# A change to a kernel

A Trainium2 kernel in raw Bass. Each change is traced through the code before it is run; then its result is given, and at the end why.

## The inputs

From the reference program:

~~~python
kernel_name = 'mk_decoder_preln_d2_seqx_r8_96b17c'
~~~

The reference program's inputs, by name, type and shape:

~~~text
x: float32 [4, 512, 128]
ctx_1024: float32 [4, 32, 128]
mask_1xSxS2_ff0: float32 [1, 512, 32]
mask_BxS2_bf0: bool [4, 32]
L0_attn_W_in: float32 [128, 4096]
L0_attn_b_in: float32 [4096]
L0_attn_W_out: float32 [1024, 128]
L0_attn_b_out: float32 [128]
L0_xattn_kernel_q: float32 [1, 1, 128, 128]
L0_xattn_kernel_k: float32 [1, 1, 128, 128]
L0_xattn_kernel_v: float32 [1, 1, 128, 128]
L0_xattn_bias_q: float32 [128]
L0_xattn_bias_k: float32 [128]
L0_xattn_bias_v: float32 [128]
L0_ffn_q_w: float32 [128, 128]
L0_ffn_q_b: float32 [128]
L0_ffn_k_w: float32 [128, 64]
L0_ffn_k_b: float32 [64]
L0_ffn_v_w: float32 [128, 64]
L0_ffn_v_b: float32 [64]
L0_ffn_o_w: float32 [128, 128]
L0_ffn_o_b: float32 [128]
L0_ffn_router_w: float32 [128, 8]
L0_ffn_router_b: float32 [8]
L0_ffn_w1: float32 [8, 128, 256]
L0_ffn_b1: float32 [8, 256]
L0_ffn_w2: float32 [8, 256, 128]
L0_ffn_b2: float32 [8, 128]
L1_attn_wq: float32 [128, 1024]
L1_attn_wk: float32 [128, 1024]
L1_attn_wv: float32 [128, 1024]
L1_attn_wo: float32 [1024, 128]
L1_attn_q_norm_w: float32 [1024]
L1_attn_k_norm_w: float32 [1024]
L1_xattn_Wq: float32 [128, 128]
L1_xattn_bq: float32 [128]
L1_xattn_Wkv: float32 [128, 256]
L1_xattn_bkv: float32 [256]
L1_xattn_Wout: float32 [128, 128]
L1_xattn_bout: float32 [128]
L1_ffn_w_gate: float32 [352, 128]
L1_ffn_w_up: float32 [352, 128]
L1_ffn_w_down: float32 [128, 352]
~~~

## The kernel

This version passes the check below. Parts that the changes do not touch are left out, as marked.

~~~python
from contextlib import ExitStack
import numpy as np
import concourse.bass as bass
from concourse import mybir
P = 128
B = 4
S = 512
QT = S // P
CK = 32
BANK = 512
BANKS = 8
H0, E0 = 16, 64
# ... lines 13 to 15 left out
HC, KPH, HDC = 16, 4, 8
GROUPS = HC // 4
# ... lines 18 to 27 left out
FI = 352
FCH = [(0, 128), (128, 128), (256, 96)]
BLK = 16
# ... lines 31 to 65 left out
def window_bias():
    slopes = (2.0 ** (-8.0 / HD1)) ** np.arange(HD1)
    out = np.zeros((3, P, HD1, P), np.float32)
    for kind, off in enumerate((0, 16, 80)):
# ... lines 70 to 97 left out
def out_key(v):
    return ("out0b", B - 1) if v >= EARLY else ("out0", v // PAIRS)
# ... lines 100 to 111 left out
def weighted_values_job(u, pool):
    return [(("PV", u), 1, [("h_done", u + 1)], pool)]
# ... lines 114 to 117 left out
def psum_jobs():
    jobs = []
    for b in range(B):
        jobs += ln_job(0, b, "A")
    jobs += [(("tb", 0), 1, [("bias_cols", 1)], "A")]
    def project_pair(u):
        return [(("K", u), 1, [("k_sb", u + 1), ("ksq", u + 1)], "A"), (("Q", u), 1, [("mq_scaled", u + 1), ("qsq", u + 1)], "A")]
    def project_values_and_gates(u):
        return [(("V", u), 1, [("v_sb", u + 1)], "A"), (("G", u), 1, [("g_sb", u + 1)], "A")]
    def query_norms(u):
        return [(("q2", u), 1, [("q2_sb", u + 1)], "A")]
    def key_norms(u):
        return [(("k2", u), 1, [("k2_sb", u + 1)], "A")]
    def scores(u, half):
        return [(("S", u, c), 1, [("guarded", 8 * u + c + 1)], "A") for c in range(4 * half, 4 * half + 4)]
    jobs += project_pair(0) + project_values_and_gates(0) + query_norms(0) + key_norms(0)
    for u in range(UNITS):
# ... lines 135 to 142 left out
        if u >= 1:
            jobs += weighted_values_job(u - 1, "PV" if u + 1 < UNITS else "cV4")
            jobs += row_sums_job(u - 1, "A" if u + 1 < UNITS else "cP")
        if after_batch(u, 3) is not None:
            jobs += ln_job(1, after_batch(u, 3), "A")
        if after_batch(u, 5) is not None:
            jobs += cross_queries_job(after_batch(u, 5), "A")
        if after_batch(u, 7) is not None:
            jobs += cross_scores_job(after_batch(u, 7), "A")
        if after_batch(u, 10) is not None:
            jobs += cross_out_job(after_batch(u, 10), "A")
        if after_batch(u, 13) is not None:
            jobs += ln_job(2, after_batch(u, 13), "A")
        if u == 4:
            jobs += [(("tb", 1), 1, [("bias_cols", 2)], "A"), (("xmask", 0), 1, [("mask_sb", 1)], "A"),
                     (("ctxT", 0), 1, [("ctxT_sb", 1)], "A")]
        if u == 6:
            jobs += [(("xk", 0), 1, [("xk_sb", 1)], "A"), (("xv", 0), 1, [("xv_sum", 1)], "A")]
        if u == 28:
            jobs += [(("tb", 2), 1, [("expand_cols", 1)], "A")]
        if u in (29, 30):
            jobs += [(("cQK", u - 29), 2, [("c_v32", 2 * (u - 29) + 2)], "A")]
        if u + 2 < UNITS:
            jobs += query_norms(u + 2) + key_norms(u + 2)
        if u >= 2 and (u - 2) % PAIRS == 0:
            b = (u - 2) // PAIRS
            jobs += [(("out0", b), 1, [("x_new", stream_no(0, b))] if b < B - 1 else [("x_part", 1)], "out0")]
# ... lines 170 to 183 left out
def stage_c_jobs():
    jobs = []
    def values_of(b):
        return [(("cV", b), 1, [("c_v", b + 1)], "cS")]
    def prepare(w):
        return (values_of(w // GROUPS) if w % GROUPS == 0 else []) + [(("cQK", w), 2, [("c_v32", 2 * w + 2)], "cP")]
    def maxima(n, j):
        return [(("cS", n, j), 1, [("c_max", 2 * n + j + 1)], "cS")]
    for n in range(CSTEPS + 20):
        if n < CSTEPS:
            jobs += maxima(n, 0)
        if 0 <= n - CLAG < CSTEPS:
            jobs += [(("cP", n - CLAG), 2, [("c_exp", n - CLAG + 1)], "cP")]
# ... lines 197 to 200 left out
        if at_window(n, 9) is not None:
            w = at_window(n, 9)
            folded = [("fold_bias", w - 3)] if w in BIAS_WINDOWS else [("folded_up", w - 7)] if w in UP_WINDOWS else []
            jobs += [(("cM", w), 1, [("c_qm", w + 1)] + folded, "cS")]
        if at_window(n, 14) is not None:
            jobs += [(("cV4", at_window(n, 14)), 1, [("c_aos", at_window(n, 14) + 1)], "cV4")]
        if at_window(n, 23) is not None:
            jobs += [(("cA", at_window(n, 23)), 1, [("c_ao", at_window(n, 23) + 1)], "cS")]
        if at_batch(n, 25) is not None:
            jobs += [(("cT", at_batch(n, 25)), 1, [("c_aot", at_batch(n, 25) + 1)], "cP")]
        if n == FOLD["turn"]:
            jobs += [(("foT", 0), 1, [("fold_turned", 1)], "cS")]
        if n == FOLD["router"]:
            jobs += [(("for", 0), 1, [("fold_router", 2)], "cS")]
        if at_batch(n, 27) is not None:
            jobs += [(("rt", at_batch(n, 27)), 1, [("r_logits", at_batch(n, 27) + 1)], "cS")]
        if n == TAIL["scores2"]:
            jobs += cross_scores_job(2, "cP")
        if n == TAIL["values0"]:
            jobs += values_of(0)
        if n == TAIL["sums31"]:
            jobs += weighted_values_job(UNITS - 1, "cV4") + row_sums_job(UNITS - 1, "cP")
        if n == TAIL["out2"]:
            jobs += cross_out_job(2, "cS")
        if n == TAIL["pieces"]:
            jobs += [(out_key(EARLY), 1, [("x_new", stream_no(0, 3))], "cS")]
        if n == TAIL["turn22"]:
            jobs += ln_job(2, 2, "cP")
        if n == TAIL["turn13"]:
            jobs += ln_job(1, 3, "cP")
        if n == TAIL["queries3"]:
            jobs += cross_queries_job(3, "cP")
        if n == TAIL["scores3"]:
            jobs += cross_scores_job(3, "cP")
        if n == TAIL["out3"]:
            jobs += cross_out_job(3, "cS")
        if n == TAIL["turn23"]:
            jobs += ln_job(2, 3, "cP")
# ... lines 239 to 243 left out
    for i in range(B * NE):
# ... lines 245 to 254 left out
        if b and e == 5:
            jobs += norm_jobs(b - 1, "all")
# ... lines 257 to 263 left out
def stage_d_jobs():
    jobs = [(("yt", 0, m), 1, [("xqk", m + 1)], "D") for m in range(2)]
    steps = B * len(TILES1)
    def start(n):
        b, ti = divmod(n, len(TILES1))
        out = []
        if ti == 0:
            for h in range(HD1):
                out += [(("dM", b, h), 1, [(("d_q", "d_k")[h % 2], HD1 // 2 * b + h // 2 + 1)], "D")]
            if b + 1 < B:
                out += [(("yt", b + 1, m), 1, [("xqk", 2 * (b + 1) + m + 1)], "D") for m in range(2)]
        return out + [(("dS", n), 2, [("d_biased", n + 1)], "D"), (("dV", n), 2, [("d_v", n + 1)], "D")]
    def finish(n):
        b, ti = divmod(n, len(TILES1))
        return [(("dO", b), 1, [("d_ot", b + 1)], "DO")] if ti == 0 else []
    def turn_out(b):
        return [(("out1", b), 1, [("x_new", 3 * B + b + 1)], "D")]
    jobs += start(0) + ln_job(3, B - 1, "D") + norm_jobs(B - 1, "D") + start(1)
    for n in range(steps):
        if n + 2 < steps:
# ... lines 284 to 288 left out
        if n >= 9 and (n - 4) % len(TILES1) == 0:
            jobs += ln_job(4, n // len(TILES1) - 1, "D")
        jobs += [(("dT", n), 2, [("d_pt", n + 1)], "D")]
    return jobs + finish(steps - 1) + turn_out(B - 1)
def stage_e_jobs():
    jobs = [(("eK", 0), 1, [("e_k", 1)])]
    jobs += [(("eV", b), 1, [("e_v4", b + 1)]) for b in range(B)]
    jobs += [(("ln", 4, B - 1), 1, [("xt_ready", 5 * B)])]
    jobs += [(("eQ", b), 1, [("e_q", b + 1)]) for b in range(B)]
    steps = B * QT
    def scores(n):
        return [(("eS", n), 1, [("e_biased", n + 1)])]
    def values(b):
        return [(("eO", b), 1, [("e_o", b + 1)])]
    def project_out(b):
        return [(("eX", b), 1, [("x_new", 4 * B + b + 1)])]
    def turn_quantized(b):
        return [(("fX", b), 1, [("f_x", b + 1)])]
    for n in range(4):
        jobs += scores(n)
    for n in range(steps):
        b, t = divmod(n, QT)
        if n + 4 < steps:
            jobs += scores(n + 4)
        jobs += [(("eT", n), 1, [("e_pt", n + 1)])]
        if t == 0 and b:
            jobs += values(b - 1)
        if t == 1 and b:
            jobs += project_out(b - 1)
        if t == 0 and b >= 2:
# ... lines 319 to 338 stand in the diff
    for key, size, read, *pool in jobs:
        name = pool[0] if pool else "all"
        at[name] += -at[name] % size
        k = POOLS[name][at[name] % len(POOLS[name])]
        waits = {}
        for j in range(k, k + size):
            for sem_name, value in user[j]:
                waits[sem_name] = max(waits.get(sem_name, 0), value)
            user[j] = read
        fulls[k] += 1
        placed[key] = (k, size, fulls[k], waits)
        at[name] += size
    return placed
def decoder_kernel(nc, a, out):
    places, n_consts = constant_places()
    placed = place_jobs(psum_jobs())
    with ExitStack() as ctx:
        def sb(name, shape, dt=F32):
            return ctx.enter_context(nc.sbuf_tensor(name, shape, dt))
        sems = {}
        def sem(name):
            if name not in sems:
                sems[name] = ctx.enter_context(nc.semaphore(name))
            return sems[name]
        PS = ctx.enter_context(nc.psum_tensor("PS", [P, BANKS, BANK], F32))
        full_sem = [ctx.enter_context(nc.semaphore(f"bank_full{k}")) for k in range(BANKS)]
        def bank(key):
            k, size = placed[key][:2]
            return PS[:, k, :] if size == 1 else PS[:, k:k + size, :]
        def full(eng, key):
            k, _, value, _ = placed[key]
            eng.wait_ge(full_sem[k], value)
# ... lines 371 to 374 left out
        ident = const("ident")
        identb = sb("identb", [P, P], BF16)
        X = sb("X", [P, B, QT, P])
# ... lines 378 to 392 left out
        for name, rows in (("L0_xattn_bias_q", 1), ("L0_xattn_bias_k", 1), ("L0_ffn_o_b", 1),
# ... lines 394 to 396 left out
            n += rows
# ... lines 398 to 417 left out
        QKROW = sb("QKROW", [1, 2 * GROUPS, P])
# ... lines 419 to 431 left out
        D, at = carve(0, [2, QT, 2, S])
# ... lines 433 to 473 left out
        for name, n in (("gate", 3 * P), ("up", 3 * P), ("down", FI)):
# ... lines 475 to 494 left out
        for shape in ([4, 32], [FI], [FI], [FI]):
# ... lines 496 to 521 left out
        WGU = flat_kvg[:, 2304:2304 + 2 * FI].rearrange("p (i n) -> p i n", i=2)
        WD = Wout[:, 0:3, :]
# ... lines 524 to 560 left out
        X_SCRATCH = []
        for at2 in (scores_at, at):
            scratch = []
            for shape in ([4, 2 * FI // BLK], [2 * FI], [2 * FI], [2 * FI]):
                t, at2 = carve(at2, shape)
                scratch.append(t)
            X_SCRATCH.append(scratch)
# ... lines 568 to 570 left out
        SG, at = carve(at, [2, 2, FI])
        HF, at = carve(at, [2, FI])
        HQ, at = carve(at, [2, 2, FI])
        HQT, at = carve(at, [2, 2, 3 * P])
        for name in ("d_weights_in", "bias_in", "e_weights_in", "gram_turned", "gram", "zy", "ss", "r_log",
                     "r_rms", "ym", "xqk", "d_q", "d_k", "d_biased", "d_v", "d_max", "d_exp", "d_norm", "d_pt",
                     "d_ot", "d_summed", "folded_weights", "folded_values", "folded_scores", "e_k", "e_v4", "e_vx", "e_kx", "e_ctx4", "e_q", "e_biased", "e_shift", "e_max",
                     "f_rounded", "f_added", "e_exp", "e_rc", "e_p", "e_pt", "e_o", "xb4", "mask_bias",
                     "f_weights_in", "f_wq", "f_w", "f_yq", "f_x", "f_silu", "f_h", "f_hq", "f_ht", "x_final"):
# ... lines 580 to 598 left out
        def turn_biases(pe, begin, done):
            pe.wait_ge(sem("expand_rows_in"), 16 * 48)
            o = begin(("tb", 2))
            for i in range(2 * GROUPS):
                mm = pe.transpose(o[:, i:i + 1], QKROW[:, i, :], ident[0:1, 0:1])
# ... lines 604 to 819 left out
        def scalar_c(act, rstd, xt_out, tail):
            def out_copy(w):
# ... lines 822 to 826 left out
                act.copy(AOS[:, w % 2], bank(("cV4", w))).then_inc(sem("c_aos"), 1)
            for n in range(CSTEPS + 21):
                m = n - CLAG
                if 0 <= m < CSTEPS:
# ... lines 831 to 833 left out
                    act.activation(PT[m % PT_SLOTS], bank(("cP", m)), ACT.Exp, scale=0.5).then_inc(sem("c_exp"), 1)
                if at_batch(n, 26) is not None:
                    b = at_batch(n, 26)
                    full(act, ("cT", b))
                    act.copy(XT[:, b], bank(("cT", b))).then_inc(sem("c_aot"), 1)
# ... lines 839 to 850 left out
            for m in range(2):
                full(act, ("gg", m))
                act.copy(GM[:, m, :], bank(("gg", m))[:, 0:P]).then_inc(sem("gram"), 1)
            for half in range(2):
                full(act, ("gn", half))
                act.copy(NVO1[:, 512 * half:512 * half + 512], bank(("gn", half))).then_inc(sem("folded_values"), 1)
            for b in range(B):
                full(act, ("rc", b))
                act.copy(CT[0:NE, b], bank(("rc", b))[0:NE, :]).then_inc(sem("r_ct"), 1)
            act.wait_ge(sem("fold_bias"), 4)
            for i in range(B * NE):
# ... lines 862 to 866 left out
                if i == 1:
                    for half in range(2):
                        full(act, ("gm", half))
                        act.copy(MQK1[:, 512 * half:512 * half + 512], bank(("gm", half))).then_inc(sem("folded_scores"), 1)
# ... lines 871 to 878 left out
            for i in range(2):
                full(act, ("fW", i))
                act.copy(WGU[:, i, :], bank(("fW", i))[:, 0:FI]).then_inc(sem("f_w"), 1)
            full(act, ("fW", 2))
            act.copy(WD[:, 0:2, :].rearrange("p c d -> p (c d)"), bank(("fW", 2))[:, 0:2 * P])
            act.copy(WD[0:96, 2, :], bank(("fW", 2))[0:96, 2 * P:3 * P]).then_inc(sem("f_w"), 1)
        def expand_weights(dve, link):
# ... lines 886 to 889 left out
            for side, src in enumerate((QW.rearrange("p (h c) -> p h c", c=HDC)[:, :, 0:KPH],
                                        KW.rearrange("p (h c) -> p h c", c=KPH))):
                dst = WX[:, side].rearrange("p g (j r) -> p (g j) r", r=32)[:, :, 0:6 * KPH]
                dve.tensor_copy(dst.rearrange("p h (t c) -> p h t c", c=KPH),
                                src.unsqueeze(2).to_broadcast([P, HC, 6, KPH])).then_inc(sem("expanded"), 1)
        def vector_c(dve, link, stats, normalize, tail):
# ... lines 896 to 912 left out
                dve.tensor_reduce(NMX[:, w % 2, t, h:h + 1], bank(("cS", n, j)), AX.X, ALU.max,
                                  negate=True).then_inc(sem("c_max"), 1)
            def split_maxima(w):
# ... lines 916 to 920 left out
                dve.tensor_tensor(part[2], RMX, part[1], ALU.subtract).then_inc(sem("c_tmx"), 1)
# ... lines 922 to 947 left out
            def router_logits(b):
                full(dve, ("rt", b))
                dve.wait_ge(sem("fold_router"), 1)
                dve.tensor_tensor(LOGITS[:, b * QT:(b + 1) * QT, :],
                                  bank(("rt", b))[:, 0:QT * NE].rearrange("p (n e) -> p n e", e=NE),
                                  RBF.unsqueeze(1).to_broadcast([P, QT, NE]), ALU.add).then_inc(sem("r_logits"), 1)
            for n in range(CSTEPS + 21):
# ... lines 955 to 959 left out
                if n == FOLD["turn"]:
                    dve.wait_ge(sem("x_new"), stream_no(0, B - 1))
                    c = NCOL["L0_ffn_o_b"]
                    dve.tensor_scalar(OBB, const("ones"), BN[:, c:c + 1], None, ALU.mult).then_inc(sem("fold_ones"), 1)
# ... lines 964 to 986 left out
            dve.tensor_tensor(LG, LOGITS, bc(TOKEN["max"]), ALU.subtract).then_inc(sem("r_shift"), 1)
# ... lines 988 to 1006 left out
            dve.tensor_tensor(CMB, WG, bc(TOKEN["weight_inv"]), ALU.mult).then_inc(sem("r_comb"), 1)
# ... lines 1008 to 1017 left out
            for i in range(B * NE):
# ... lines 1019 to 1038 left out
                dve.tensor_tensor(TMP[:, i % 2].rearrange("p (t d) -> p t d", t=QT),
                                  bank(("h2", i)).rearrange("p (t d) -> p t d", t=QT),
                                  CMB[:, b * QT:(b + 1) * QT, e].unsqueeze(2).to_broadcast([P, QT, P]),
                                  ALU.mult).then_inc(sem("weighed"), 1)
                if e == NE - 1:
                    dve.wait_ge(sem("summed"), i + 1)
                    dve.wait_ge(sem("xy"), b + 1)
                    dve.scalar_tensor_tensor(out=X[:, b], in0=ACC[:, b % 2].rearrange("p (t d) -> p t d", t=QT),
                                             scalar=0.3, in1=X[:, b], op0=ALU.mult, op1=ALU.add).then_inc(sem("x_new"), 1)
        def stack(pool, w):
# ... lines 1049 to 1053 left out
            pool.tensor_tensor(R1, V32, HI, ALU.subtract).then_inc(sem("c_rest"), 1)
# ... lines 1055 to 1061 left out
            pool.tensor_tensor(STK[:, w % 4], R1, MID, ALU.subtract).then_inc(sem("c_stack"), 1)
            if w + 1 < WINS:
                pool.wait_ge(sem("c_stack"), w + 1)
        def pool_c(pool):
            for w in range(2, WINS):
                stack(pool, w)
                if 4 <= w < 4 + B:
                    b = w - 4
                    pool.wait_ge(sem("ln_y"), norm_no(2, b))
                    pool.tensor_tensor(X[:, b], X[:, b], Y[:, b], ALU.add).then_inc(sem("xy"), 1)
# ... lines 1072 to 1172 left out
        def scalar_d(act, rstd, xt_out):
            act.preload_act_table_set("natural_log_exp_and_others")
            rstd(3, B - 1)
            def turn_y(b):
                for m in range(2):
                    full(act, ("yt", b, m))
                    act.copy(XQK[:, b % 2, m], bank(("yt", b, m))).then_inc(sem("xqk"), 1)
            def start(n):
                b, ti = divmod(n, len(TILES1))
                if ti == 0:
                    for h in range(1, HD1, 2):
                        full(act, ("dM", b, h))
                        act.copy(QT1[:, h], bank(("dM", b, h))).then_inc(sem("d_k"), 1)
# ... lines 1186 to 1198 left out
            def sum_out(b):
# ... lines 1200 to 1202 left out
                act.copy(OT1, bank(("dO", b))).then_inc(sem("d_ot"), 1)
# ... lines 1204 to 1224 left out
        def squared_norms(dve, b):
            for m in range(2):
# ... lines 1227 to 1229 left out
                dve.tensor_tensor(ZY[:, m], Y[:, b], bank(("z", b, m)).rearrange("p (t d) -> p t d", t=QT),
                                  ALU.mult).then_inc(sem("zy"), 1)
            dve.wait_ge(sem("zy"), 2 * b + 2)
            dve.tensor_reduce(SS[:, b], ZY, AX.X, ALU.add).then_inc(sem("ss"), 1)
        def vector_d(dve, link, stats, normalize, add_to_stream):
# ... lines 1235 to 1241 left out
            def scale_y(b):
                dve.wait_ge(sem("r_rms"), b + 1)
                for m in range(2):
                    if b:
                        full(dve, ("yt", b - 1, m))
                    dve.tensor_tensor(YM[:, m], Y[:, b], RMS[:, b, m].unsqueeze(2).to_broadcast([P, QT, P]),
                                      ALU.mult).then_inc(sem("ym"), 1)
            def start(n):
# ... lines 1250 to 1262 left out
                dve.scalar_tensor_tensor(out=SM[0:nq, n % 3].rearrange("p h c -> p (h c)"),
                                         in0=bank(("dS", n))[0:nq].rearrange("p k c -> p (k c)"), scalar=SCALE1,
                                         in1=BM[0:nq, kind].rearrange("p h c -> p (h c)"),
                                         op0=ALU.mult, op1=ALU.add).then_inc(sem("d_biased"), 1)
                dve.wait_ge(sem("d_biased"), n + 1)
                dve.tensor_reduce(NM1[0:nq, n % 3], SM[0:nq, n % 3], AX.X, ALU.max, negate=True).then_inc(sem("d_max"), 1)
# ... lines 1269 to 1272 left out
            def weights(n):
# ... lines 1274 to 1276 left out
                dve.tensor_tensor(SM[0:nq, n % 3], SM[0:nq, n % 3],
                                  RC1[0:nq, n % 3].unsqueeze(2).to_broadcast([nq, HD1, P]), ALU.mult).then_inc(sem("d_norm"), 1)
# ... lines 1279 to 1295 left out
        def tensor_e(pe, begin, done, ln_turn):
# ... lines 1297 to 1308 left out
            def turn_quantized(b):
                pe.wait_ge(sem("f_yq"), b + 1)
                o = begin(("fX", b))
                for t in range(QT):
                    mm = pe.transpose(o[:, t * P:(t + 1) * P], YQ[:, b % 2, t, :], ident)
                done(mm, ("fX", b))
# ... lines 1315 to 1336 left out
            for n in range(STEPS):
# ... lines 1338 to 1343 left out
                for g in range(4):
                    mm = pe.transpose(o[:, g * P:(g + 1) * P], p[:, g * P:(g + 1) * P], ident)
# ... lines 1346 to 1353 left out
            gate_and_up(pe, begin, done, 0)
# ... lines 1355 to 1357 left out
        def scalar_e(act, rstd, xt_out):
# ... lines 1359 to 1369 left out
            def turned(n):
                b, t = divmod(n, QT)
                full(act, ("eT", n))
                act.copy(PTE[:, b % 2, :, t * P:(t + 1) * P], bank(("eT", n)).rearrange("p (g q) -> p g q", g=4)
                         ).then_inc(sem("e_pt"), 1)
            def out_copy(b):
                full(act, ("eO", b))
                act.copy(OTE[:, b % 2], bank(("eO", b))).then_inc(sem("e_o"), 1)
            for n in range(STEPS + 3):
# ... lines 1379 to 1392 left out
                if t == 3 and b >= 2:
                    quantized_out(act, b - 2)
            out_copy(B - 1)
            quantized_out(act, B - 2)
        def quantized_out(act, b):
            full(act, ("fX", b))
            act.copy(XQT[:, b], bank(("fX", b))).then_inc(sem("f_x"), 1)
        def vector_e(dve, link, stats, normalize, add_to_stream):
            stats(4, B - 1)
            link(dve.tensor_copy(MB[:].rearrange("p b j -> p (b j)"), MK8[:]))
            dve.tensor_scalar(MB[:], MB[:], -3e38, 10.0, ALU.mult, ALU.mult).then_inc(sem("mask_bias"), 1)
            dve.tensor_copy(CT4.rearrange("p b (r j) -> p b r j", r=4),
                            CTXT[:].rearrange("p (b j) -> p b j", b=B).unsqueeze(2).to_broadcast([P, B, 4, CK])
# ... lines 1406 to 1408 left out
            for b in range(B):
                dve.tensor_tensor(KX[:, b], KTX[:, b].unsqueeze(1).to_broadcast([P, HX, CK]),
                                  const("xhead").unsqueeze(2).to_broadcast([P, HX, CK]), ALU.mult).then_inc(sem("e_kx"), 1)
# ... lines 1412 to 1414 left out
            def values(b):
                dve.wait_ge(sem("e_v4"), b + 1)
                dve.tensor_tensor(VX[:, b], V4[:, b].unsqueeze(1).to_broadcast([P, 4, P]),
                                  const("vhead").rearrange("p (g c) -> p g c", g=4), ALU.mult).then_inc(sem("e_vx"), 1)
            dve.wait_ge(sem("mask_bias"), 1)
            def shift(n):
# ... lines 1421 to 1426 left out
                dve.scalar_tensor_tensor(out=SE[:, n % 3], in0=bank(("eS", n)).rearrange("p (h j) -> p h j", h=HX),
                                         scalar=SCALEX, in1=MB[:, b].unsqueeze(1).to_broadcast([P, HX, CK]),
                                         op0=ALU.mult, op1=ALU.add).then_inc(sem("e_biased"), 1)
                dve.wait_ge(sem("e_biased"), n + 1)
                dve.tensor_reduce(NME[:, n % 2], SE[:, n % 3], AX.X, ALU.max).then_inc(sem("e_max"), 1)
            def sums(n):
# ... lines 1433 to 1435 left out
                link(dve.tensor_reduce(SUE[:, n % 3], PE1[:, n % 5], AX.X, ALU.add))
# ... lines 1437 to 1454 left out
            hidden(dve, link, 0, None)
# ... lines 1456 to 1458 left out
        def quantize_y(dve, link, b, last=0):
            dve.wait_ge(sem("ln_y"), norm_no(5, b))
            if b:
                dve.wait_ge(sem("f_yq"), b)
            if b >= 2:
                full(dve, ("fX", b - 2))
            quantize(dve, link, X_SCRATCH[1], P, Y[:, b].rearrange("p t d -> p (t d)"), S, YQ[:, b % 2].rearrange("p t d -> p (t d)"), "f_yq", last)
        def pool_e(pool):
            pool.wait_ge(sem("e_weights_in"), 16 * 6)
            def add_bias(b):
                pool.wait_ge(sem("ln_y"), norm_no(4, b))
                pool.tensor_tensor(X[:, b], X[:, b], EW["bias_out"].unsqueeze(1).to_broadcast([P, QT, P]),
                                   ALU.add).then_inc(sem("xb4"), 1)
            for b in range(B - 1):
                add_bias(b)
            def normalized(n):
                pool.wait_ge(sem("e_rc"), n + 1)
                pool.tensor_tensor(PE1[:, n % 5], PE1[:, n % 5], RCE[:, n % 3].unsqueeze(2).to_broadcast([P, HX, CK]),
                                   ALU.mult).then_inc(sem("e_p"), 1)
            for n in range(STEPS + 2):
                if n < STEPS:
                    pool.wait_ge(sem("e_max"), n + 1)
                    pool.tensor_tensor(SE[:, n % 3], SE[:, n % 3], NME[:, n % 2].unsqueeze(2).to_broadcast([P, HX, CK]),
                                       ALU.subtract).then_inc(sem("e_shift"), 1)
                if n >= 2:
# ... lines 1484 to 1490 stand in the diff
                pool.wait_ge(sem("f_rounded"), n + 1)
                if n >= 2:
                    full(pool, ("fT", n - 2))
                scales = scratch[0][:, 1, 0:2 * FI // BLK].unsqueeze(2).to_broadcast([P, 2 * FI // BLK, BLK])
# ... lines 1495 to 1501 stand in the diff
            by = lambda t: t[r, 0:n].rearrange("p (k i) -> p k i", i=BLK)
            wide = lambda t: t.unsqueeze(2).to_broadcast([rows, blocks, BLK])
            v = src.rearrange("p (k i) -> p k i", i=BLK)
            A, M, T = (t[r, 0:n] for t in scratch[1:4])
            link(dve.tensor_reduce(amax, v, AX.X, ALU.max, apply_absolute_value=True))
            if last:
                dve.wait_ge(sem("f_hq"), last)
            link(dve.tensor_scalar(sc, amax, float(np.float32(1 / 6)), 1e-12, ALU.mult, ALU.max))
# ... lines 1510 to 1515 stand in the diff
            if dst is None:
                added.then_inc(sem(name), 1)
                return
            link(added)
            link(dve.tensor_tensor(T, T, M, ALU.subtract))
            dve.tensor_tensor(dst.rearrange("p (k i) -> p k i", i=BLK), by(scratch[3]), wide(sc), ALU.mult
                              ).then_inc(sem(name), 1)
        STEPSF = B * QT // 2
        def gate_and_up(pe, begin, done, n):
            b, t = divmod(2 * n, QT)
            pe.wait_ge(sem("f_x"), b + 1)
            for i, key in enumerate(("fG", "fU")):
                o = begin((key, n))
# ... lines 1529 to 1575 stand in the diff
                if n == 0:
# ... lines 1577 to 1608 stand in the diff
                if b == 1:
                    sp.dma_start(C[:], a["consts"]).then_inc(sem("consts_in"), 16)
                sp.dma_start(X[:, b], a["x"][b].rearrange("(t p) d -> p t d", p=P)).then_inc(sem(f"x_in{b}"), 16)
            b_in = a["L0_attn_b_in"].rearrange("(r e) -> r e", e=E0)
            for half in range(2):
                sp.dma_start(BROW[:, half * 64:half * 64 + 64], b_in).then_inc(sem("rows_in"), 16)
            w_in = a["L0_attn_W_in"].rearrange("d (h k e) -> d k h e", k=4, e=E0)
            for heads, name in ((slice(0, 2), "win_first_in"), (slice(2, H0), "win_in")):
                if name == "win_in":
                    sp.dma_start(BV[:], a["L0_attn_b_in"].rearrange("(h k e) -> h k e", k=4, e=E0)[:, 2, :]
                                 .partition_broadcast(P)).then_inc(sem("bv_in"), 16)
                sp.dma_start(WQ[:, 0, heads], w_in[:, 0, heads]).then_inc(sem(name), 16)
                for kind in range(3):
                    sp.dma_start(WKVG[:, kind, heads], w_in[:, kind + 1, heads]).then_inc(sem(name), 16)
            sp.dma_start(Bout[:], a["L0_attn_b_out"].partition_broadcast(P)).then_inc(sem("bcast_in"), 16)
            sp.dma_start(Wout[:], a["L0_attn_W_out"].rearrange("(c p) d -> p c d", p=P)).then_inc(sem("bcast_in"), 16)
            for name in NCOL:
                src = a[name]
                src = src.rearrange("e (c f) -> (e c) f", f=P) if name == "L0_ffn_b1" else src.rearrange("(r f) -> r f", f=P)
                sp.dma_start(NROW[NCOL[name]:NCOL[name] + src.shape[0], :], src).then_inc(sem("cols_in"), 16)
            for i, name in enumerate(("kernel_q", "kernel_k", "kernel_v")):
                sp.dma_start(XK[:, i, :], a["L0_xattn_" + name][0, 0]).then_inc(sem("xw_in"), 16)
            sp.dma_start(BXV[:], a["L0_xattn_bias_v"].partition_broadcast(P)).then_inc(sem("xw_in"), 16)
            sp.dma_start(CTX[:], a["ctx_1024"].rearrange("b s d -> (b s) d")).then_inc(sem("xw_in"), 16)
            for b in range(B):
                sp.dma_start(MSK[:, :, b * CK:(b + 1) * CK],
                             a["mask_1xSxS2_ff0"][0].rearrange("(t p) s -> p t s", p=P)).then_inc(sem("xw_in"), 16)
            for t, src in ((QW, a["L0_ffn_q_w"]), (KW, a["L0_ffn_k_w"]), (VW, a["L0_ffn_v_w"]), (OW, a["L0_ffn_o_w"]),
# ... lines 1637 to 1640 left out
                sp.dma_start(t[:], src).then_inc(sem("cw_in"), 16)
            sp.wait_ge(sem("row_set"), 2)
            for t in range(6):
                for side, src in enumerate((a["L0_ffn_q_b"].rearrange("(o g j c) -> o g j c", o=1, g=GROUPS, j=4)[:, :, :, 0:KPH],
                                            a["L0_ffn_k_b"].rearrange("(o g j c) -> o g j c", o=1, g=GROUPS, j=4))):
                    for g in range(GROUPS):
                        dst = QKROW[:, side * GROUPS + g, :].rearrange("o (j r) -> o j r", j=4)[:, :, t * KPH:(t + 1) * KPH]
                        sp.dma_start(dst, src[:, g]).then_inc(sem("expand_rows_in"), 16)
            sp.wait_ge(sem("g_sb"), UNITS)
            sp.wait_ge(sem("q_stack"), UNITS)
            for t, src in ((WQK1[0], a["L1_attn_wq"]), (WQK1[1], a["L1_attn_wk"]), (WV1, a["L1_attn_wv"]),
                           (WO1, a["L1_attn_wo"].rearrange("(h p) d -> p h d", p=P))):
                sp.dma_start(t, src).then_inc(sem("d_weights_in"), 16)
            sp.dma_start(MK8[:], a["mask_BxS2_bf0"].rearrange("b s -> (b s)").partition_broadcast(P)
                         ).then_inc(sem("d_weights_in"), 16)
            sp.wait_ge(sem("x_new"), stream_no(0, B - 1))
            for name in ("gate", "up"):
                w = a["L1_ffn_w_" + name]
                for c, (r0, n) in enumerate(FCH):
                    sp.dma_start(FW[name][0:n, c * P:(c + 1) * P], w[r0:r0 + n, :]).then_inc(sem("f_weights_in"), 16)
            sp.dma_start(FW["down"], a["L1_ffn_w_down"]).then_inc(sem("f_weights_in"), 16)
            sp.wait_ge(sem("weighed"), B * NE)
            sp.wait_ge(sem("x_new"), 3 * B)
            sp.dma_start(BM, a["window_bias"].rearrange("p (k h c) -> p k h c", k=3, h=HD1)
                         ).then_inc(sem("bias_in"), 16)
            wkv = a["L1_xattn_Wkv"]
            for name, src in (("q", a["L1_xattn_Wq"]), ("k", wkv[:, 0:P]), ("v", wkv[:, P:2 * P]),
                              ("out", a["L1_xattn_Wout"]), ("bias_v", a["L1_xattn_bkv"][P:2 * P].partition_broadcast(P)),
# ... lines 1669 to 1675 stand in the diff
        def _(pe):
            order = iter(placed)
            def begin(key):
                assert next(order) == key, key
                for name, value in placed[key][3].items():
                    pe.wait_ge(sem(name), value)
                return bank(key)
            def done(mm, key):
                mm.then_inc(full_sem[placed[key][0]], 1)
            def transposes(key, src):
                o = begin(key)
                for t in range(QT):
                    mm = pe.transpose(o[:, t * P:(t + 1) * P], src[:, t, :], ident)
                done(mm, key)
            def ln_turn(k, b):
                pe.wait_ge(sem("ln_y"), norm_no(k, b))
                transposes(("ln", k, b), Y[:, b])
            def wpair(p, kind):
                return WKVG[:, kind, 2 * p:2 * p + 2, :].rearrange("p h e -> p (h e)")
            def project_pair(u):
                b, p = divmod(u, PAIRS)
                o = begin(("K", u))
                done(pe.matmul(o, wpair(p, 0), XT[:, b], start=True, stop=True), ("K", u))
# ... lines 1699 to 1736 left out
            def weighted_values(u):
                pe.wait_ge(sem("v_sb"), u + 1)
                o = begin(("PV", u))
                for kt in range(QT):
                    if kt % 2 == 0:
                        pe.wait_ge(sem("w_ready"), 2 * u + kt // 2 + 1)
                    for hd in range(2):
                        mm = pe.matmul(o[hd * 64:hd * 64 + 64, :], VA[:, u % 3, kt, hd * 64:hd * 64 + 64],
                                       D[:, u % 2, kt, hd, :], start=kt == 0, stop=kt == QT - 1)
                done(mm, ("PV", u))
# ... lines 1747 to 1784 left out
            def turn_constants():
                pe.wait_ge(sem("cols_in"), 16 * len(NCOL))
                o = begin(("tb", 1))
                done(pe.transpose(o[:, 0:N_COLS], NROW[0:N_COLS, :], ident[0:N_COLS, 0:N_COLS]), ("tb", 1))
# ... lines 1789 to 1791 left out
                done(pe.transpose(o[:, 0:P], CTX[:], ident), ("ctxT", 0))
# ... lines 1793 to 1803 left out
            done(pe.transpose(o[:, 0:64], BROW[:], ident[0:64, 0:64]), ("tb", 0))
# ... lines 1805 to 1881 left out
        def _(act):
# ... lines 1883 to 1887 left out
            def xt_out(k, b):
                full(act, ("ln", k, b))
                act.copy(XT[:, b], bank(("ln", k, b))).then_inc(sem("xt_ready"), 1)
            def chunk(u, half):
                return D[:, u % 2, 2 * half:2 * half + 2].rearrange("p k h q -> p (k h q)")
# ... lines 1893 to 1895 left out
            def weights(u):
# ... lines 1897 to 1902 left out
                between(u)
# ... lines 1904 to 1913 left out
            def between(u):
                if after_batch(u, 1) is not None:
                    rstd(1, after_batch(u, 1))
                if after_batch(u, 3) is not None:
                    xt_out(1, after_batch(u, 3))
                if after_batch(u, 5) is not None:
                    cross_queries_out(after_batch(u, 5))
                if after_batch(u, 7) is not None:
                    cross_scores_out(after_batch(u, 7))
                if after_batch(u, 11) is not None:
                    rstd(2, after_batch(u, 11))
                if after_batch(u, 13) is not None:
                    xt_out(2, after_batch(u, 13))
                if u == 4:
                    full(act, ("xmask", 0))
                    act.copy(MT, bank(("xmask", 0))).then_inc(sem("mask_sb"), 1)
                    full(act, ("ctxT", 0))
                    act.copy(CTXT[:], bank(("ctxT", 0))[:, 0:P]).then_inc(sem("ctxT_sb"), 1)
                if u == 6:
                    full(act, ("xk", 0))
                    act.wait_ge(sem("bias_cols"), 2)
                    c = NCOL["L0_xattn_bias_k"]
                    act.activation(xkT, bank(("xk", 0))[:, 0:P], ACT.Relu, bias=BN[:, c:c + 1]).then_inc(sem("xk_sb"), 1)
                if u in (29, 30):
                    heads_out(act, u - 29)
# ... lines 1939 to 1981 left out
        def _(dve):
            steps = [0]
            def link(ins):
                steps[0] += 1
                ins.then_inc(sem("dve_chain"), 1)
                dve.wait_ge(sem("dve_chain"), steps[0])
# ... lines 1988 to 2011 left out
            def evacuate_pair(u):
# ... lines 2013 to 2020 left out
                dve.scalar_tensor_tensor(out=KSQ, in0=bank(("K", u)), scalar=BKP[:, p:p + 1], in1=SK[:, u % 2, :],
                                         op0=ALU.add, op1=ALU.mult).then_inc(sem("ksq"), 1)
                dve.wait_ge(sem("mq_scaled"), u + 1)
                dve.scalar_tensor_tensor(out=QSQ, in0=bank(("Q", u)), scalar=BQP[:, p:p + 1], in1=MQ[:, u % 2, :],
                                         op0=ALU.add, op1=ALU.mult).then_inc(sem("qsq"), 1)
            def evacuate_values(u):
                p = u % PAIRS
                full(dve, ("V", u))
                dve.tensor_tensor(VA[:, u % 3], bank(("V", u)).rearrange("p (k e) -> p k e", k=QT),
                                  BV[:, 2 * p:2 * p + 2, :].rearrange("p h e -> p (h e)").unsqueeze(1)
                                  .to_broadcast([P, QT, P]), ALU.add).then_inc(sem("v_sb"), 1)
            def query_norms(u):
# ... lines 2033 to 2035 left out
                dve.tensor_scalar(QX, bank(("q2", u)), -0.5, None, ALU.mult).then_inc(sem("q2_sb"), 1)
# ... lines 2037 to 2055 left out
                dve.tensor_scalar(D[:, u % 2, kt, hd, :], bank(("S", u, c)), K2[:, u % 2, kt, hd:hd + 1], 1e-30,
                                  ALU.add, ALU.max).then_inc(sem("guarded"), 1)
            def gated(u):
# ... lines 2059 to 2065 left out
                dve.tensor_tensor(HT[:, u % 3, :], bank(("PV", u)), GR, ALU.mult).then_inc(sem("h_done"), 1)
# ... lines 2067 to 2083 left out
            dve.tensor_copy(identb[:], ident).then_inc(sem("identb_ready"), 1)
# ... lines 2085 to 2094 left out
            dve.tensor_scalar(PIECES[:], const("ones"), const("is_piece"), None, ALU.mult).then_inc(sem("pieces_set"), 1)
# ... lines 2096 to 2174 left out
        def _(pool):
# ... lines 2176 to 2179 left out
            def sum_weights(u):
# ... lines 2181 to 2183 left out
                pool.tensor_tensor(WSUM[:, u % 2], D[:, u % 2, 0], D[:, u % 2, 1], ALU.add).then_inc(sem("w_paired"), 1)
# ... lines 2185 to 2187 left out
                pool.tensor_tensor(WPAIR, D[:, u % 2, 2], D[:, u % 2, 3], ALU.add).then_inc(sem("w_paired"), 1)
                pool.wait_ge(sem("w_paired"), 2 * u + 2)
                pool.tensor_tensor(WSUM[:, u % 2], WSUM[:, u % 2], WPAIR, ALU.add).then_inc(sem("w_summed"), 1)
            def split_norms(u):
# ... lines 2192 to 2194 left out
                pool.tensor_scalar(HIQ, QX, const("piece_drops_high"), 0.0, ALU.mult, ALU.add).then_inc(sem("q_high"), 1)
# ... lines 2196 to 2198 left out
                pool.tensor_tensor(R1Q, QX, HIQ, ALU.subtract).then_inc(sem("q_rest"), 1)
                pool.wait_ge(sem("q_rest"), u + 1)
                pool.tensor_scalar(MIDQ, R1Q, const("piece_drops_mid"), 0.0, ALU.mult, ALU.add).then_inc(sem("q_mid"), 1)
# ... lines 2202 to 2204 left out
                pool.tensor_tensor(STKQ[:, u % 2], R1Q, MIDQ, ALU.subtract).then_inc(sem("q_stack"), 1)
            def scale_gates(u):
# ... lines 2207 to 2210 left out
                pool.tensor_tensor(GR, GA[:, u % 3, :], RR, ALU.mult).then_inc(sem("gr"), 1)
# ... lines 2212 to 2252 left out
~~~

## The check

Each version is built for the chip and then run in the instruction-level simulator with its race detector on. The run must end, and the outputs must be finite and agree with the reference within bounds. A version can fail by a data race, a semaphore race, a deadlock, NaN or inf, wrong values, a read of memory that it has not written, or a refusal by the build. The simulator fills memory that was never written with NaN and refuses most reads of bytes that still belong to an earlier tile.

## Change 1, to the kernel above

~~~diff
--- before.py
+++ after.py
@@ -319,20 +319,22 @@
             jobs += turn_quantized(b - 2)
     return jobs + gate_and_up_jobs(0) + values(B - 1) + project_out(B - 1) + turn_quantized(B - 2)
 def gate_and_up_jobs(n):
-    return [(("fG", n), 2, [("f_silu", n + 1)]), (("fU", n), 2, [("f_h", n + 1)])]
+    return [(("fG", n), 2, [("f_silu", n + 1)], "fG"), (("fU", n), 2, [("f_h", n + 1)], "fU")]
 def stage_f_jobs():
-    jobs = []
-    steps = B * QT // 2
-    for n in range(steps):
-        if n == 4:
-            jobs += [(("fX", B - 1), 1, [("f_x", B)])]
-        if n + 1 < steps:
-            jobs += gate_and_up_jobs(n + 1)
-        if n:
-            jobs += [(("fD", n - 1), 1, [("x_final", n)])]
-        jobs += [(("fT", n), 2, [("f_ht", n + 1)])]
-    return jobs + [(("fD", steps - 1), 1, [("x_final", steps)])]
-POOLS = {"all": range(BANKS), "D": range(0, 6), "DO": range(6, 8), "A": range(0, 6), "PV": range(6, 7), "out0": range(7, 8), "cS": range(0, 3), "cV4": range(3, 4), "cP": range(4, 8)}
+    jobs = gate_and_up_jobs(1)
+    last = B * QT // 2 - 1
+    for n in range(last + 1):
+        if n == QUANTIZED_AT:
+            jobs += [(("fX", B - 1), 1, [("f_x", B)], "fG")]
+        if n + 2 <= last:
+            jobs += gate_and_up_jobs(n + 2)
+        if n < last:
+            jobs += [(("fT", n), 2, [("f_ht", n + 1)], "fT")]
+        else:
+            jobs += [(("fL", j), 1, [("f_ht", last + 1 + j)], "fT") for j in range(2)]
+    return jobs
+QUANTIZED_AT = 4
+POOLS = {"fG": range(2, 4), "fU": range(4, 8), "fT": range(0, 2), "all": range(BANKS), "D": range(0, 6), "DO": range(6, 8), "A": range(0, 6), "PV": range(6, 7), "out0": range(7, 8), "cS": range(0, 3), "cV4": range(3, 4), "cP": range(4, 8)}
 def place_jobs(jobs):
     at = {name: 0 for name in POOLS}
     fulls, user, placed = [0] * BANKS, [[]] * BANKS, {}
@@ -1484,7 +1486,7 @@
                     normalized(n - 2)
                 if n == 6:
                     add_bias(B - 1)
-            for n in range(STEPSF):
+            for n in range(STEPSF - 1):
                 scratch = X_SCRATCH[n % 2]
                 pool.wait_ge(sem("f_added"), n + 1)
                 pool.tensor_tensor(scratch[3], scratch[3], scratch[2], ALU.subtract).then_inc(sem("f_rounded"), 1)
@@ -1495,7 +1497,7 @@
                 by = lambda t: t.rearrange("p (k i) -> p k i", i=BLK)
                 pool.tensor_tensor(by(HQ[:, n % 2].rearrange("p t n -> p (t n)")), by(scratch[3]), scales, ALU.mult
                                    ).then_inc(sem("f_hq"), 1)
-        def quantize(dve, link, scratch, rows, src, n, dst, name, last=0):
+        def quantize(dve, link, scratch, rows, src, n, dst, name, last=0, between=None):
             blocks = n // BLK
             r = slice(0, rows)
             amax, sc, rc = (scratch[0][r, k, 0:blocks] for k in range(3))
@@ -1510,6 +1512,8 @@
             link(dve.reciprocal(rc, sc))
             link(dve.scalar_tensor_tensor(out=by(scratch[1]), in0=v, scalar=1.0 - 2.0 ** -24, in1=wide(rc),
                                           op0=ALU.mult, op1=ALU.mult))
+            if between:
+                between()
             link(dve.tensor_scalar(M.bitcast(U32), A.bitcast(U32), 0x7F800000, None, ALU.bitwise_and))
             link(dve.tensor_scalar(M, M, 1.0, 3.0 * 2.0 ** 21, ALU.max, ALU.mult))
             added = dve.tensor_tensor(T, A, M, ALU.add)
@@ -1529,47 +1533,63 @@
                 for j in range(2):
                     mm = pe.matmul(o[:, j, 0:FI], XQT[:, b, (t + j) * P:(t + j + 1) * P], WGU[:, i, :], start=True, stop=True)
                 done(mm, (key, n))
+        def sum_of(n):
+            return bank(("fU", n))[:, :, FI:FI + P]
         def tensor_f(pe, begin, done):
-            def down(n):
-                pe.wait_ge(sem("f_ht"), n + 1)
-                o = begin(("fD", n))
-                for j in range(2):
+            last = STEPSF - 1
+            def down(n, halves=(0, 1)):
+                if n >= 2:
+                    pe.wait_ge(sem("x_final"), n - 1)
+                for j in halves:
+                    pe.wait_ge(sem("f_ht"), n + 1 + (j if n == last else 0))
                     for c, (r0, k) in enumerate(FCH):
-                        mm = pe.matmul(o[:, j * P:(j + 1) * P], HQT[0:k, n % 2, j, c * P:(c + 1) * P], WD[0:k, c, :],
+                        mm = pe.matmul(sum_of(n)[:, j, :], HQT[0:k, n % 2, j, c * P:(c + 1) * P], WD[0:k, c, :],
                                        start=c == 0, stop=c == 2)
-                done(mm, ("fD", n))
+                    if n == last or j == 1:
+                        mm.then_inc(sem("f_d"), 1)
+            def turn_half(o, n, j):
+                for c, (r0, k) in enumerate(FCH):
+                    mm = pe.transpose(o[0:k, c * P:(c + 1) * P], HQ[:, n % 2, j, r0:r0 + k], ident)
+                return mm
+            gate_and_up(pe, begin, done, 1)
             for n in range(STEPSF):
-                if n == 4:
+                if n == QUANTIZED_AT:
                     pe.wait_ge(sem("f_yq"), B)
                     o = begin(("fX", B - 1))
                     for t in range(QT):
                         mm = pe.transpose(o[:, t * P:(t + 1) * P], YQ[:, (B - 1) % 2, t, :], ident)
                     done(mm, ("fX", B - 1))
-                if n + 1 < STEPSF:
-                    gate_and_up(pe, begin, done, n + 1)
+                if n + 2 < STEPSF:
+                    gate_and_up(pe, begin, done, n + 2)
                 if n:
                     down(n - 1)
-                pe.wait_ge(sem("f_hq"), n + 1)
-                o = begin(("fT", n))
-                for j in range(2):
-                    for c, (r0, k) in enumerate(FCH):
-                        mm = pe.transpose(o[0:k, j, c * P:(c + 1) * P], HQ[:, n % 2, j, r0:r0 + k], ident)
-                done(mm, ("fT", n))
-            down(STEPSF - 1)
+                if n < last:
+                    pe.wait_ge(sem("f_hq"), n + 1)
+                    o = begin(("fT", n))
+                    for j in range(2):
+                        mm = turn_half(o[:, j, :], n, j)
+                    done(mm, ("fT", n))
+                else:
+                    for j in range(2):
+                        pe.wait_ge(sem("f_hq"), n + 1 + j)
+                        done(turn_half(begin(("fL", j)), n, j), ("fL", j))
+            for j in range(2):
+                down(last, (j,))
         def silu(act, n):
             full(act, ("fG", n))
             if n >= 2:
                 act.wait_ge(sem("f_h"), n - 1)
             act.activation(SG[:, n % 2], bank(("fG", n))[:, :, 0:FI], ACT.Silu).then_inc(sem("f_silu"), 1)
         def scalar_f(act, rstd):
+            last = STEPSF - 1
             def turned(n):
                 full(act, ("fT", n))
                 if n >= 2:
-                    full(act, ("fD", n - 2))
+                    act.wait_ge(sem("f_d"), n - 1)
                 act.copy(HQT[:, n % 2, :, 0:2 * P], bank(("fT", n))[:, :, 0:2 * P])
                 act.copy(HQT[0:96, n % 2, :, 2 * P:3 * P], bank(("fT", n))[0:96, :, 2 * P:3 * P]).then_inc(sem("f_ht"), 1)
-            for n in range(STEPSF):
-                if n == 4:
+            for n in range(last):
+                if n == QUANTIZED_AT:
                     quantized_out(act, B - 1)
                 if n + 1 < STEPSF:
                     silu(act, n + 1)
@@ -1577,32 +1597,51 @@
                     act.preload_act_table_set("natural_log_exp_and_others")
                     rstd(5, B - 1)
                 turned(n)
+            act.wait_ge(sem("f_d"), last - 1)
+            for j in range(2):
+                full(act, ("fL", j))
+                act.copy(HQT[:, last % 2, j, 0:2 * P], bank(("fL", j))[:, 0:2 * P])
+                act.copy(HQT[0:96, last % 2, j, 2 * P:3 * P], bank(("fL", j))[0:96, 2 * P:3 * P]).then_inc(sem("f_ht"), 1)
         def hidden(dve, link, n, add):
             dve.wait_ge(sem("f_silu"), n + 1)
             full(dve, ("fU", n))
             if n:
                 dve.wait_ge(sem("f_added"), n)
             dve.tensor_tensor(HF, SG[:, n % 2], bank(("fU", n))[:, :, 0:FI], ALU.mult).then_inc(sem("f_h"), 1)
-            if n >= 2:
-                add(n - 2)
             dve.wait_ge(sem("f_h"), n + 1)
             quantize(dve, link, X_SCRATCH[n % 2], P, HF.rearrange("p t n -> p (t n)"), 2 * FI, None, "f_added",
-                     max(n - 1, 0))
+                     max(n - 1, 0), add if n >= 2 else None)
         def vector_f(dve, link, normalize):
+            last = STEPSF - 1
             def add(n):
                 b, t = divmod(2 * n, QT)
-                full(dve, ("fD", n))
-                dve.tensor_tensor(X[:, b, t:t + 2], X[:, b, t:t + 2], bank(("fD", n))[:, 0:2 * P].rearrange("p (t d) -> p t d", t=2),
-                                  ALU.add).then_inc(sem("x_final"), 1)
-            for n in range(STEPSF):
-                if n:
-                    hidden(dve, link, n, add)
+                dve.wait_ge(sem("f_d"), n + 1)
+                dve.tensor_tensor(X[:, b, t:t + 2], X[:, b, t:t + 2], sum_of(n), ALU.add).then_inc(sem("x_final"), 1)
+            for n in range(1, STEPSF):
+                hidden(dve, link, n, lambda: add(n - 2))
                 if n == 1:
                     normalize(5, B - 1)
                 if n == 2:
                     quantize_y(dve, link, B - 1, n)
-            add(STEPSF - 2)
-            add(STEPSF - 1)
+            scratch = X_SCRATCH[last % 2]
+            by = lambda t, j: t[:, j * FI:(j + 1) * FI].rearrange("p (k i) -> p k i", i=BLK)
+            blocks = FI // BLK
+            dve.wait_ge(sem("f_added"), last + 1)
+            link(dve.tensor_tensor(scratch[3], scratch[3], scratch[2], ALU.subtract))
+            full(dve, ("fT", last - 2))
+            hq = HQ[:, last % 2].rearrange("p t n -> p (t n)")
+            for j in range(2):
+                scales = scratch[0][:, 1, j * blocks:(j + 1) * blocks].unsqueeze(2).to_broadcast([P, blocks, BLK])
+                if j:
+                    dve.wait_ge(sem("f_hq"), last + 1)
+                else:
+                    dve.wait_ge(sem("f_hq"), last)
+                dve.tensor_tensor(by(hq, j), by(scratch[3], j), scales, ALU.mult).then_inc(sem("f_hq"), 1)
+            add(last - 1)
+            b, t = divmod(2 * last, QT)
+            for j in range(2):
+                dve.wait_ge(sem("f_d"), last + 1 + j)
+                dve.tensor_tensor(X[:, b, t + j], X[:, b, t + j], sum_of(last)[:, j], ALU.add).then_inc(sem("x_final"), 1)
         @block.sync
         def _(sp):
             for b in range(B):
@@ -1669,7 +1708,7 @@
                               ("bias_out", a["L1_xattn_bout"].partition_broadcast(P))):
                 sp.dma_start(EW[name], src).then_inc(sem("e_weights_in"), 16)
             for b in range(B):
-                sp.wait_ge(sem("x_final"), QT // 2 * (b + 1))
+                sp.wait_ge(sem("x_final"), QT // 2 * (b + 1) + (1 if b == B - 1 else 0))
                 sp.dma_start(out[b].rearrange("(t p) d -> p t d", p=P), X[:, b]).then_inc(sem("out_done"), 16)
             sp.wait_ge(sem("out_done"), 16 * B)
         @block.tensor
~~~

### Trace

1. The diff, hunk by hunk.
- `gate_and_up_jobs`: `fG` moves to pool "fG" (banks 2-3), `fU` to pool "fU" (banks 4-7).
- `stage_f_jobs`: gate/up now runs two steps ahead. `fX` of batch 3 goes to pool "fG", `fT` and two single `fL` jobs go to pool "fT" (banks 0-1), and the `fD` jobs go away.
- Pool engine loop: 7 trips instead of 8, touching `f_rounded` and `f_hq`.
- `quantize` and `hidden`: a `between` hook now runs the add in mid-quantize.
- `tensor_f`: `down` writes `sum_of(n)`, columns 352:480 of the `fU` banks, and increments `f_d`.
- `scalar_f`: `turned` waits on `f_d`; the last step copies two halves.
- `vector_f`: the last quantize scaling is on VectorE, followed by split final adds.
- sync: the last batch waits for `x_final` 9.

2. Constants. B = 4 and QT = 4, so `STEPSF` = 8 and `last` = 7. `sum_of` covers columns 352 to 479, inside the 512 of a bank. `fU` sits in banks 4-5 for even n and in 6-7 for odd n. `fT` is always at bank 0 with size 2. `fL` 0 takes bank 0 and `fL` 1 takes bank 1. `fG` has two banks and size 2, so it always starts at bank 2: there is a single slot.

3. Does the order of `begin` calls match the jobs? The jobs give g(1), then per n: `fX` at 4, g(n+2), `fT` n. `tensor_f` calls `gate_and_up(1)`, then `fX`, `gate_and_up(n + 2)`, `down` (which has no `begin`), and `fT`. At n = 7 both have `fL` 0 and 1. The assertion `next(order) == key` holds for the printed part.

4. Final counts.
- `f_d`: one for each of down 0..6, then two, which makes 9. VectorE waits for 8 and 9.
- `x_final`: seven adds and two halves make 9, matching `QT // 2 * 4 + 1`.
- `f_hq`: 7 from GpSimd, then 8 and 9 from VectorE, whose waits are 7 and 8. TensorE waits for 8 and 9.
- `f_ht`: 7 from `turned`, then 8 and 9. `down(7)` waits for 8 and 9.
All of these agree.

5. Slot reuse at the end. `HQT` slot 1 is rewritten after `act.wait_ge(sem("f_d"), last - 1)`, that is 6, so `down(5)` has finished reading. `HQ` slot 1 is rewritten after `full(dve, ("fT", last - 2))`, so the transposes of step 5 are complete. Columns 352:480 are reused by `down(n)` only after `x_final` n-1, which is `add(n - 2)`.

6. Is the lambda `lambda: add(n - 2)` bound late? It is called inside the same trip of the Python loop, so n is current. For n = 1, `add if n >= 2 else None` passes None. `HF` is still guarded by `f_added`.

7. Do matmuls in a shared bank disturb data? `down(n)` with `start` clears has_written over the bank, not the data, and `fU(n+2)` is already a complete single matmul per half. The PSUM page says bits alone are cleared, so the values survive.

8. Bank sharing in time. `down(0)` writes banks 4-5, and `hidden(2)` reads `bank(("fU", 2))[:, :, 0:FI]` in the same banks. VectorE waits for `f_silu` 3, `fU` full and `f_added` 2. None of these is raised by `down(0)`, which follows `gate_and_up(3)` on TensorE. The bytes are disjoint, yet the Trainium skill (PSUM) says that two engines on one bank and quadrant collide even at disjoint columns. This is a possible overlap that depends on timing. It remains open as a second fault.

9. Waits of the `fG` slot. User of bank 2 after `fG(n)` is `("f_silu", n + 1)`. First trips: `fG(2)`, in TensorE trip 0, waits for `f_silu` 2. ScalarE trip 0 issues `silu(act, 1)`, which brings it to 2, before `turned(0)`. `turned(0)` needs `fT` 0, which follows `gate_and_up(2)` on TensorE. The order is consistent. Middle trip 3: `fG(5)` waits for `f_silu` 5. ScalarE trip 3 issues `silu(4)` before `turned(3)`. That advances too.

10. Now `fX` of batch 3. Before it, jobs `fG` 0..5 have moved `at["fG"]` to 12, so 12 % 2 = 0 and `fX` lands in bank 2. `user[2]` is then the read list of `fG(5)`, `[("f_silu", 6)]`. Thus `begin(("fX", B - 1))` in TensorE trip 4 executes `pe.wait_ge(sem("f_silu"), 6)`.

11. Who raises `f_silu` to 6? Only `silu(act, 5)`: `silu(n)` makes the value n + 1. In `scalar_f`, `silu(act, n + 1)` with n = 4 is that call. The printed order in the trip is `if n == QUANTIZED_AT: quantized_out(act, B - 1)` first, and then `if n + 1 < STEPSF: silu(act, n + 1)`. `quantized_out` starts with `full(act, ("fX", b))`, a wait on `bank_full2` for the very count that the `fX` transposes give.

12. Could that full wait be met by an earlier increment? Each job whose first bank is 2 increments `bank_full2` once, and `fX` has the next number after `fG(5)`. The next increment after `fX` would be `fG(6)`, which is behind `fX` on TensorE. So ScalarE holds at `bank_full2` with `f_silu` at 5, while TensorE holds at `f_silu` 6 before its first `fX` transpose. Neither queue can pass its wait.

13. Did the old placement avoid this? There, `fX` came at trip 4 with only `gate_and_up` up to 4 issued before it, and `silu(4)` belongs to ScalarE trip 3. The extra step of lookahead puts `fG(5)` before `fX`, and the shared pool makes `fX` wait for its reader. The ScalarE order did not move with it.

14. Is the point reached? `f_yq` 4 comes from `quantize_y` in VectorE trip 2. It needs `ln_y` for norm 5 (`normalize(5, B - 1)` in trip 1) and `fX` 1, from stage E. `fG(5)` needs `f_silu` 5, which is available, and `fU(5)` needs `f_h` 4. Nothing printed stops earlier. The omitted tail of stage E holds `silu(0)`; the verdict does not depend on its place there.

15. Weighing. The cycle between ScalarE trip 4 and TensorE trip 4 is there on every schedule. The shared-bank access of step 8 depends on timing and on bank-level checking of disjoint columns. The certain fault ranks first: the forecast is that the run stops with TensorE waiting for `f_silu` 6 and ScalarE waiting for `fX`.

Verdict before the run: it deadlocks (chance of passing: 3 in 100).

### Result

The version failed with a data race.

~~~text
PsumBankConflict: PSUM bank conflict (core 0): DVE READ(PS) and the earlier PE WRITE(PS) both use PSUM bank 4, partitions 0-31, and nothing orders them: the earlier instruction is PE instruction #3699 and engine DVE is only synchronized with PE instructions through #3692.
Prior Instruction I-6095 :  PE Matmult out=[dt.float32@PS_set+2400:[[4096, 128], [1, 128]]] in=[dt.float32@Wout_set+256:[[1024, 96], [1, 128]], dt.float32@ARENA_set+25776:[[31412, 96], [1, 128]]] start_tensor_calc=False stop_tensor_calc=True tile_size=(128, 128) tile_position=(0, 0) 
Current Instruction I-11660 : DVE TensorTensor wait:S[f_added]>=2 out=[dt.float32@ARENA_set+23408:[[31412, 128], [1, 704]]] in=[dt.float32@ARENA_set+22000:[[31412, 128], [1, 704]], dt.float32@PS_set+2048:[[4096, 128], [512, 2], [1, 352]]] op=AluOpType.mult  update:S[f_h]++1
~~~

## Trying a fix

Step 8 found it: the PE write at PS+2400, bank 4 column 352, is `down(0)`; the DVE read, waiting for `f_added` 2, is `hidden(2)`. The sum needs banks already drained and guarded. Steps 10 to 12 also hold, so `silu` must precede `quantized_out`.

~~~diff
--- before.py
+++ after.py
@@ -1535,5 +1535,5 @@
                 done(mm, (key, n))
         def sum_of(n):
-            return bank(("fU", n))[:, :, FI:FI + P]
+            return bank(("fU", (n + 1) % STEPSF))[:, :, FI:FI + P]
         def tensor_f(pe, begin, done):
             last = STEPSF - 1
@@ -1541,4 +1541,6 @@
                 if n >= 2:
                     pe.wait_ge(sem("x_final"), n - 1)
+                if n < last:
+                    pe.wait_ge(sem("f_h"), n + 2)
                 for j in halves:
                     pe.wait_ge(sem("f_ht"), n + 1 + (j if n == last else 0))
@@ -1590,8 +1592,8 @@
                 act.copy(HQT[0:96, n % 2, :, 2 * P:3 * P], bank(("fT", n))[0:96, :, 2 * P:3 * P]).then_inc(sem("f_ht"), 1)
             for n in range(last):
+                if n + 1 < STEPSF:
+                    silu(act, n + 1)
                 if n == QUANTIZED_AT:
                     quantized_out(act, B - 1)
-                if n + 1 < STEPSF:
-                    silu(act, n + 1)
                 if n == 0:
                     act.preload_act_table_set("natural_log_exp_and_others")
~~~

`down(n)` now shares banks with `fU` n+1 and n+3. Waiting for `f_h` n+2 clears the former's read; `add(n)`, inside `hidden(n + 2)`, orders the sum before the latter's read. `down(7)` falls in banks 4-5, after `add(5)`. Raising `f_silu` to 6 before waiting for `fX` opens the cycle. The new waits point only to earlier work. The remaining risk is a fault in the unexercised tail or left-out lines. Chance of passing: 86 in 100.

The patched version passed the check.

The run confirms that the race and the predicted stall are both gone; the patched version was not run on a chip. The patch cures the fault. For `down(0)` to `down(4)` the `f_h` wait only repeats that of `gate_and_up(n + 3)`; it adds order for `down(5)` and `down(6)`, which give up overlap with the reads of `hidden(6)` and `hidden(7)`. No run tested the three hunks apart. Waits before `down` and `gate_and_up` could have kept the old banks (not run).

## Why change 1 failed

The deciding rule comes from the Trainium skill's PSUM page: two engines on one bank and quadrant at the same time collide whichever columns they touch. Before the change `fD` was a placed job, so its `begin` waited for the bank's last listed reader. `sum_of` has no `begin`, and nothing stood in for that wait.

The stall has its own rule: a queue must not wait for a result whose producer waits for a count that the same queue raises later.

On a chip the two accesses can overlap, giving `PSUM_COLLISION` and wrong reads or no overlap, depending on timing (not run).

The trace in hindsight. Step 15 went wrong. Step 8 had the exact pair and the missing wait, yet step 15 said that it "depends on timing" and put the stall first. Step 14's "Nothing printed stops earlier" was false for the same reason. The detector asks whether anything orders the accesses, so step 8 was certain to be flagged once both ran, and both come before TensorE's trip 4.

The stall of steps 10 to 13 holds on the printed lines, but no run showed it alone. The patched version lacks it, since `silu(act, n + 1)` now comes first.

Step 5 checked columns, not banks. In the failing version `gate_and_up(n + 4)` writes the banks that `add(n)` reads and waits for `f_h` n+3, which `hidden(n + 2)` raises before its `between()` call. That is a second unordered pair of the same kind (not run). Moving the sums removes it: the next gate-and-up job on the new banks is that of n+5, which waits for `f_h` n+4, raised after `add(n)`.

Step 7's point about data surviving is right but does not answer a collision.

To carry over. When a matmul result is moved into spare columns of a bank that is in rotation, list every engine's access to that bank for the trips in flight and find what orders each pair of accesses by different engines, be it one wait or a chain of waits. Where a stall and an unordered pair are both found, see whether both accesses run without passing the stalled waits; if they do, rank the pair first, treating it as certain for the race detector.
